# A change to a kernel

A Trainium2 kernel in Tile. Each change is traced through the code before it is run; then its result is given, and at the end why.

## The inputs

From the reference program:

~~~python
kernel_name = 'mk_macaron_d1_jaxref_r8_9a9d88'
~~~

The reference program's inputs, by name, type and shape:

~~~text
L0_attn_X: float32 [16, 256, 256]
L0_attn_Wq: float32 [256, 512]
L0_attn_Wk: float32 [256, 256]
L0_attn_Wv: float32 [256, 256]
L0_attn_Wo: float32 [512, 256]
L0_ffn_w_norm: float32 [256]
L0_ffn_w_router: float32 [256, 32]
L0_ffn_w_gate: float32 [32, 256, 176]
L0_ffn_w_up: float32 [32, 256, 176]
L0_ffn_w_down: float32 [32, 176, 256]
L0_ffn_sw_gate: float32 [256, 704]
L0_ffn_sw_up: float32 [256, 704]
L0_ffn_sw_down: float32 [704, 256]
L0_ffn_w_shared_gate: float32 [256, 1]
~~~

## The kernel

This version passes the check below.

~~~python
from contextlib import ExitStack
import numpy as np
import concourse.bass as bass
import concourse.tile as tile
from concourse import mybir
from concourse._compat import with_exitstack
F32 = mybir.dt.float32
BF16 = mybir.dt.bfloat16
I32 = mybir.dt.int32
AF = mybir.ActivationFunctionType
ALU = mybir.AluOpType
AX = mybir.AxisListType
PSUM = bass.MemoryType.PSUM
DRAM = bass.MemoryType.DRAM
P = 128
NB, T, C = 16, 256, 256
NTOK = NB * T
NT = NTOK // P
GT = 4
NG = NT // GT
GW = GT * P
NH, NKV, HD = 16, 8, 32
E, TOPK, F = 32, 4, 176
FH = F // 2
FS = 704
FC = [(0, 128), (128, 128), (256, 128), (384, 128), (512, 128), (640, 64)]
CAP = 128
LN_EPS = 1e-5
RMS_EPS = 1e-6
SOFTCAP = 50.0
QK_SCALE = 256.0 ** -0.5
TINY = float(np.finfo(np.float32).tiny)
XW = C + E
_COLS = {}
_n = 0
for _name, _w in [("ident", P), ("rot", P), ("cos", T), ("sin", T), ("triu", P), ("iota", CAP),
                  ("ustrict", NT), ("last", P), ("slot", 1), ("spare", 1), ("base", 1)]:
    _COLS[_name] = (_n, _w)
    _n += _w
NCONST = _n
def _constants():
    k = np.zeros((P, NCONST), np.float32)
    def put(name, value):
        o, w = _COLS[name]
        k[: value.shape[0], o : o + w] = value
    put("ident", np.eye(P))
    rot = np.zeros((P, P))
    for h in range(P // HD):
        for d in range(HD // 2):
            rot[h * HD + d + HD // 2, h * HD + d] = -1.0
            rot[h * HD + d, h * HD + d + HD // 2] = 1.0
    put("rot", rot)
    inv = (1.0 / np.float32(10000.0) ** (np.arange(0, HD, 2).astype(np.float32) / np.float32(HD))).astype(np.float32)
    freqs = np.arange(T, dtype=np.float32)[:, None] * inv[None, :]
    emb = np.concatenate([freqs, freqs], -1)
    put("cos", np.tile(np.cos(emb).T, (P // HD, 1)))
    put("sin", np.tile(np.sin(emb).T, (P // HD, 1)))
    put("triu", np.triu(np.ones((P, P))))
    put("iota", np.tile(np.arange(CAP) + 0.5, (P, 1)))
    put("ustrict", np.triu(np.ones((NT, NT)), 1))
    last = np.zeros((NT, P))
    last[NT - 1] = 1.0
    put("last", last)
    p = np.arange(P)[:, None]
    put("slot", p + 0.5)
    put("spare", p + NTOK - P)
    put("base", p * P)
    return k
@with_exitstack
def macaron_kernel(ctx: ExitStack, tc: tile.TileContext, X, Wq, Wk, Wv, Wo, w_norm, w_router, w_gate, w_up,
                   w_down, sw_gate, sw_up, sw_down, w_shared_gate, consts, out):
    nc = tc.nc
    xf = X.rearrange("b t c -> (b t) c")
    of = out.rearrange("b t c -> (b t) c")
    cpool = ctx.enter_context(tc.tile_pool(name="consts", bufs=1))
    dram = ctx.enter_context(tc.tile_pool(name="dram", bufs=1, space=DRAM))
    stat = ctx.enter_context(tc.tile_pool(name="stat", bufs=4))
    rows = ctx.enter_context(tc.tile_pool(name="rows", bufs=3))
    ps2 = ctx.enter_context(tc.tile_pool(name="ps2", bufs=2, space=PSUM))
    ps1 = ctx.enter_context(tc.tile_pool(name="ps1", bufs=2, space=PSUM))
    kc = cpool.tile([P, NCONST], F32, name="kc")
    nc.sync.dma_start(kc, consts)
    def const(name, parts=P):
        o, w = _COLS[name]
        return kc[:parts, o : o + w]
    ident, rot = const("ident"), const("rot")
    cosb = const("cos").unsqueeze(1).to_broadcast([P, 2, T])
    sinb = const("sin").unsqueeze(1).to_broadcast([P, 2, T])
    slot = const("slot")
    triu = cpool.tile([P, P], BF16, name="triu")
    nc.vector.tensor_copy(triu, const("triu"))
    zero = cpool.tile([P, XW], F32, name="zero")
    nc.gpsimd.memset(zero, 0.0)
    eps_ln = cpool.tile([P, 1], F32, name="eps_ln")
    nc.gpsimd.memset(eps_ln, LN_EPS)
    eps_rms = cpool.tile([P, 1], F32, name="eps_rms")
    nc.gpsimd.memset(eps_rms, RMS_EPS)
    wnorm = cpool.tile([P, C], F32, name="wnorm")
    nc.sync.dma_start(wnorm, w_norm.partition_broadcast(P))
    wr = cpool.tile([P, 2, E + 1], F32, name="wr")
    nc.sync.dma_start(wr[:, :, 0:E], w_router.rearrange("(c p) e -> p c e", p=P))
    nc.sync.dma_start(wr[:, :, E : E + 1], w_shared_gate.rearrange("(c p) e -> p c e", p=P))
    x = cpool.tile([P, NT, C], F32, name="x")
    for g in range(NG):
        nc.sync.dma_start(
            x[:, g * GT : (g + 1) * GT, :], xf[g * GW : (g + 1) * GW, :].rearrange("(t p) c -> p t c", p=P)
        )
    swg = cpool.tile([P, 2, FS], F32, name="swg")
    nc.sync.dma_start(swg, sw_gate.rearrange("(c p) f -> p c f", p=P))
    swu = cpool.tile([P, 2, FS], F32, name="swu")
    nc.sync.dma_start(swu, sw_up.rearrange("(c p) f -> p c f", p=P))
    swd = cpool.tile([P, len(FC), C], F32, name="swd")
    nc.sync.dma_start(swd[:, 0:5, :], sw_down[0:640, :].rearrange("(c p) d -> p c d", p=P))
    nc.sync.dma_start(swd[0:64, 5, :], sw_down[640:FS, :])
    wq = cpool.tile([P, 2, 2, 2, P], F32, name="wq")
    for c in range(2):
        for m in range(2):
            for s in range(2):
                nc.sync.dma_start(
                    wq[:, c, m, s].rearrange("p (i d) -> p i d", d=HD),
                    Wq[c * P : (c + 1) * P, m * 256 : (m + 1) * 256]
                    .rearrange("p (i s d) -> p s i d", s=2, d=HD)[:, s],
                )
    wk = cpool.tile([P, 2, C], F32, name="wk")
    nc.sync.dma_start(wk, Wk.rearrange("(c p) d -> p c d", p=P))
    wv = cpool.tile([P, 2, C], F32, name="wv")
    nc.sync.dma_start(wv, Wv.rearrange("(c p) d -> p c d", p=P))
    wo = cpool.tile([P, 2, 2, C], F32, name="wo")
    for m in range(2):
        for i in range(4):
            nc.sync.dma_start(
                wo[HD * i : HD * (i + 1), m],
                Wo.rearrange("(m i s d) c -> m i d s c", m=2, i=4, s=2)[m, i],
            )
    ones = cpool.tile([P, HD], F32, name="ones")
    nc.gpsimd.memset(ones, 1.0)
    xnT = cpool.tile([P, 2, NTOK], F32, name="xnT")
    mask = cpool.tile([P, E, NT], BF16, name="mask")
    gate = cpool.tile([P, NT], F32, name="gate")
    xtab, acc = [], []
    for n in range(2):
        xt_ = dram.tile([NTOK + CAP, XW], F32, name=f"xtab{n}")
        nc.sync.dma_start(xt_[NTOK:, :], zero)
        ac_ = dram.tile([NTOK + CAP, C], F32, name=f"acc{n}")
        r = (NTOK + CAP) // P
        nc.sync.dma_start(
            ac_.rearrange("(p r) d -> p r d", r=r), zero[:, 0:C].unsqueeze(1).to_broadcast([P, r, C])
        )
        xtab.append(xt_)
        acc.append(ac_)
    def moments(g):
        mv = stat.tile([P, GT, 2], F32, name="mv")
        for t in range(GT):
            st = stat.tile([P, 6], F32, name="st")
            nc.vector.bn_stats(st, x[:, g * GT + t, :])
            nc.vector.bn_aggr(mv[:, t, :], st)
        s1 = stat.tile([P, GT], F32, name="s1")
        nc.scalar.activation(s1, mv[:, :, 1], AF.Sqrt, bias=eps_ln)
        nc.vector.reciprocal(s1, s1)
        return mv, s1
    def route(n, g):
        mv, s1 = moments(g)
        s2 = stat.tile([P, GT], F32, name="s2")
        nc.vector.tensor_mul(s2, s1, s1)
        nc.vector.tensor_mul(s2, s2, mv[:, :, 1])
        nc.scalar.activation(s2, s2, AF.Sqrt, bias=eps_rms)
        nc.vector.reciprocal(s2, s2)
        xr = rows.tile([P, GT, XW], F32, name="xr", bufs=2)
        yield
        for t in range(GT):
            i = g * GT + t
            h = rows.tile([P, C], F32, name="h")
            nc.vector.tensor_scalar(h, x[:, i, :], mv[:, t, 0:1], s1[:, t : t + 1], ALU.subtract, ALU.mult)
            nc.vector.scalar_tensor_tensor(xr[:, t, 0:C], h, s2[:, t : t + 1], wnorm, ALU.mult, ALU.mult)
            nc.vector.scalar_tensor_tensor(x[:, i, :], h, 0.5, x[:, i, :], ALU.mult, ALU.add)
            pt = ps1.tile([P, 2, P], F32, tag="mm", name="pt")
            for c in range(2):
                nc.tensor.transpose(pt[:, c, :], xr[:, t, c * P : (c + 1) * P], ident)
            nc.scalar.copy(xnT[:, :, i * P : (i + 1) * P], pt)
            pl = ps1.tile([P, E + 1], F32, tag="mm", name="pl")
            for c in range(2):
                nc.tensor.matmul(
                    pl, lhsT=xnT[:, c, i * P : (i + 1) * P], rhs=wr[:, c, :], start=(c == 0), stop=(c == 1)
                )
            lg = stat.tile([P, E + 1], F32, name="lg")
            nc.vector.tensor_copy(lg, pl)
            nc.vector.tensor_copy(gate[:, i : i + 1], lg[:, E : E + 1])
            top = stat.tile([P, 8], F32, name="top")
            nc.vector.max(top, lg[:, 0:E])
            nmax = stat.tile([P, 1], F32, name="nmax")
            nc.vector.tensor_scalar_mul(nmax, top[:, 0:1], -1.0)
            ex = stat.tile([P, E], F32, name="ex")
            tot = stat.tile([P, 1], F32, name="tot")
            nc.scalar.activation(ex, lg[:, 0:E], AF.Exp, bias=nmax, accum_out=tot)
            nc.vector.reciprocal(tot, tot)
            pr = stat.tile([P, E + 4], F32, name="pr")
            nc.vector.memset(pr[:, E : E + 4], -1.0)
            nc.vector.tensor_scalar_mul(ex, ex, tot)
            nc.vector.scalar_tensor_tensor(pr[:, 0:E], ex, TINY, ex, ALU.is_ge, ALU.mult)
            nc.vector.max(top, pr[:, 0:E])
            nc.vector.memset(top[:, TOPK:8], -1.0)
            hit = stat.tile([P, E + 4], F32, name="hit")
            nc.vector.match_replace(hit, top, pr, 2.0)
            nc.vector.tensor_single_scalar(mask[:, :, i], hit[:, 0:E], 1.5, ALU.is_gt)
            nc.gpsimd.tensor_copy(xr[:, t, C:XW], pr[:, 0:E])
            yield
        nc.sync.dma_start(xtab[n][g * GW : (g + 1) * GW, :].rearrange("(t p) c -> p t c", p=P), xr)
    def slots(pool, idx):
        EG = 8
        iota = const("iota", NT).unsqueeze(1).to_broadcast([NT, EG, CAP])
        for q in range(E // EG):
            pc = ps2.tile([P, EG, P], F32, tag="big", name="pc")
            for e in range(EG):
                nc.tensor.matmul(pc[:NT, e, :], lhsT=mask[:, q * EG + e, :], rhs=triu, start=True, stop=True)
            cum = pool.tile([NT, EG, P + 1], F32, name="cum")
            nc.scalar.copy(cum[:, :, 0:P], pc[:NT])
            cnt = pool.tile([NT, EG], F32, name="cnt")
            nc.vector.tensor_copy(cnt, cum[:, :, P - 1])
            px = ps1.tile([P, EG], F32, tag="mm", name="px")
            nc.tensor.matmul(px[:NT, :], lhsT=const("ustrict", NT), rhs=cnt, start=True, stop=True)
            lo = pool.tile([NT, EG], F32, name="lo")
            nc.vector.tensor_copy(lo, px[:NT, :])
            hi = pool.tile([NT, EG], F32, name="hi")
            nc.vector.tensor_add(hi, lo, cnt)
            pn = ps1.tile([P, EG], F32, tag="mm", name="pn")
            nc.tensor.matmul(pn, lhsT=const("last", NT), rhs=hi, start=True, stop=True)
            empty = pool.tile([P, EG], F32, name="empty")
            nc.vector.tensor_scalar(empty, pn, slot, const("spare"), ALU.is_le, ALU.mult)
            nc.vector.tensor_add(cum[:, :, 0:P], cum[:, :, 0:P], lo.unsqueeze(2).to_broadcast([NT, EG, P]))
            nc.vector.tensor_copy(cum[:, :, P : P + 1], const("base", NT).unsqueeze(1).to_broadcast([NT, EG, 1]))
            sel = pool.tile([NT, EG, CAP], F32, name="sel")
            nc.vector.tensor_tensor(sel, iota, lo.unsqueeze(2).to_broadcast([NT, EG, CAP]), ALU.is_ge)
            past = pool.tile([NT, EG, CAP], F32, name="past")
            nc.vector.tensor_tensor(past, iota, hi.unsqueeze(2).to_broadcast([NT, EG, CAP]), ALU.is_ge)
            nc.gpsimd.tensor_sub(sel, sel, past)
            row = pool.tile([P, EG], F32, name="row")
            for e0 in range(0, EG, 3):
                ne = min(3, EG - e0)
                pa = ps1.tile([P, 3, P + 1], F32, tag="mm", name="pa")
                for e in range(ne):
                    nc.tensor.matmul(pa[:, e, :], lhsT=sel[:, e0 + e, :], rhs=cum[:, e0 + e, :], start=True, stop=True)
                le = pool.tile([P, 3, P], F32, name="le")
                nc.vector.tensor_single_scalar(le[:, :ne, :], pa[:, :ne, 0:P], slot, ALU.is_le)
                nc.vector.tensor_reduce(row[:, e0 : e0 + ne], le[:, :ne, :], AX.X, ALU.add)
                nc.vector.tensor_add(row[:, e0 : e0 + ne], row[:, e0 : e0 + ne], pa[:, :ne, P])
            nc.vector.tensor_add(idx[:, q * EG : (q + 1) * EG], row, empty)
    def shared(pool, g, sg):
        act = pool.tile([P, len(FC), GW], F32, name="act", bufs=2)
        cols = slice(g * GW, (g + 1) * GW)
        for k, (f0, fw) in enumerate(FC):
            pg = ps2.tile([P, 2, GW], F32, tag="big", name="pg")
            for s, w in enumerate((swg, swu)):
                for c in range(2):
                    nc.tensor.matmul(
                        pg[:fw, s, :], lhsT=w[:, c, f0 : f0 + fw], rhs=xnT[:, c, cols], start=(c == 0), stop=(c == 1)
                    )
            si = pool.tile([P, GW], F32, name="si", bufs=2)
            nc.scalar.activation(si[:fw, :], pg[:fw, 0, :], AF.Silu)
            nc.vector.tensor_mul(act[:fw, k, :], si[:fw, :], pg[:fw, 1, :])
        for t in range(GT):
            i = g * GT + t
            po = ps1.tile([P, C], F32, tag="mm", name="po")
            for k, (f0, fw) in enumerate(FC):
                nc.tensor.matmul(
                    po, lhsT=act[:fw, k, t * P : (t + 1) * P], rhs=swd[:fw, k, :], start=(k == 0),
                    stop=(k == len(FC) - 1),
                )
            nc.vector.scalar_tensor_tensor(x[:, i, :], po, sg[:, i : i + 1], x[:, i, :], ALU.mult, ALU.add)
    def expert(pool, n, e, idx):
        wgu = pool.tile([P, 2, 2, F], F32, name="wgu", bufs=4)
        nc.sync.dma_start(wgu[:, 0], w_gate[e].rearrange("(c p) f -> p c f", p=P))
        nc.sync.dma_start(wgu[:, 1], w_up[e].rearrange("(c p) f -> p c f", p=P))
        wd = pool.tile([FH, 2, C], F32, name="wd", bufs=4)
        nc.sync.dma_start(wd, w_down[e].rearrange("(c p) d -> p c d", p=FH))
        xg = pool.tile([P, XW], F32, name="xg", bufs=4)
        nc.gpsimd.indirect_dma_start(
            out=xg, out_offset=None, in_=xtab[n],
            in_offset=bass.IndirectOffsetOnAxis(ap=idx[:, e : e + 1], axis=0),
            bounds_check=NTOK + CAP - 1, oob_is_err=True,
        )
        pt = ps1.tile([P, 2, P], F32, tag="mm", name="pte")
        for c in range(2):
            nc.tensor.transpose(pt[:, c, :], xg[:, c * P : (c + 1) * P], ident)
        xgT = pool.tile([P, 2, P], F32, name="xgT", bufs=2)
        nc.scalar.copy(xgT, pt)
        pg = ps1.tile([P, 2, 2, P], F32, tag="aux", name="pge")
        for s in range(2):
            for k in range(2):
                for c in range(2):
                    nc.tensor.matmul(
                        pg[:FH, s, k, :], lhsT=wgu[:, s, c, k * FH : (k + 1) * FH], rhs=xgT[:, c, :],
                        start=(c == 0), stop=(c == 1),
                    )
        si = pool.tile([FH, 2, P], F32, name="sie", bufs=2)
        nc.scalar.activation(si, pg[:FH, 0], AF.Silu)
        nc.vector.tensor_mul(si, si, pg[:FH, 1])
        po = ps1.tile([P, C], F32, tag="aux", name="poe")
        for k in range(2):
            nc.tensor.matmul(po, lhsT=si[:, k, :], rhs=wd[:, k, :], start=(k == 0), stop=(k == 1))
        y = pool.tile([P, C], F32, name="y", bufs=3)
        nc.vector.tensor_scalar(y, po, xg[:, C + e : C + e + 1], 0.5, ALU.mult, ALU.mult)
        nc.gpsimd.indirect_dma_start(
            out=acc[n], out_offset=bass.IndirectOffsetOnAxis(ap=idx[:, e : e + 1], axis=0),
            in_=y, in_offset=None, bounds_check=NTOK + CAP - 1, oob_is_err=True, compute_op=ALU.add,
        )
    def experts_and_shared(n):
        with tc.tile_pool(name=f"ffn{n}", bufs=2) as pool:
            idx = pool.tile([P, E], I32, name="idx", bufs=1)
            sg = pool.tile([P, NT], F32, name="sg", bufs=1)
            with tc.tile_pool(name=f"slots{n}", bufs=1) as sp:
                slots(sp, idx)
            nc.scalar.activation(sg, gate, AF.Sigmoid)
            nc.vector.tensor_scalar_mul(sg, sg, 0.5)
            per = -(-E // (NG - 1))
            for g in range(NG):
                shared(pool, g, sg)
                for e in range(g * per, min(E, (g + 1) * per)):
                    expert(pool, n, e, idx)
    def add_experts(pool, n, g, bufs):
        a = pool.tile([P, GT, C], F32, name="a", bufs=bufs)
        nc.sync.dma_start(a, acc[n][g * GW : (g + 1) * GW, :].rearrange("(t p) c -> p t c", p=P))
        nc.gpsimd.tensor_add(x[:, g * GT : (g + 1) * GT, :], x[:, g * GT : (g + 1) * GT, :], a)
    def project(pool, g, made):
        add_experts(pool, 0, g, 1)
        mv, s1 = moments(g)
        hT = pool.tile([P, 2, GW], F32, name="hT", bufs=1)
        v = pool.tile([P, GT, NKV, HD], F32, name="v", bufs=2)
        qT = pool.tile([P, 2, 2, GW], F32, name="qT", bufs=2)
        kT = pool.tile([P, 2, GW], F32, name="kT", bufs=2)
        made.extend([qT, kT, v])
        yield
        for t in range(GT):
            h = rows.tile([P, C], F32, name="h")
            nc.vector.tensor_scalar(
                h, x[:, g * GT + t, :], mv[:, t, 0:1], s1[:, t : t + 1], ALU.subtract, ALU.mult
            )
            pt = ps1.tile([P, 2, P], F32, tag="mm", name="pta")
            for c in range(2):
                nc.tensor.transpose(pt[:, c, :], h[:, c * P : (c + 1) * P], ident)
            nc.vector.tensor_copy(hT[:, :, t * P : (t + 1) * P], pt)
            pv = ps1.tile([P, C], F32, tag="mm", name="pv")
            for c in range(2):
                nc.tensor.matmul(
                    pv, lhsT=hT[:, c, t * P : (t + 1) * P], rhs=wv[:, c, :], start=(c == 0), stop=(c == 1)
                )
            nc.vector.tensor_copy(v[:, t], pv.rearrange("p (h d) -> p h d", d=HD))
            yield
        for m in range(2):
            parts = [(kT[:, m, :], wk[:, :, m * P : (m + 1) * P])]
            parts += [(qT[:, m, s, :], wq[:, :, m, s, :]) for s in range(2)]
            for dst, weights in parts:
                pq = ps2.tile([P, 2, GW], F32, tag="big", name="pq")
                for c in range(2):
                    nc.tensor.matmul(
                        pq[:, 0, :], lhsT=weights[:, c, :], rhs=hT[:, c, :], start=(c == 0), stop=(c == 1)
                    )
                q0 = pool.tile([P, GW], F32, name="q0", bufs=2)
                nc.scalar.copy(q0, pq[:, 0, :])
                nc.tensor.matmul(pq[:, 1, :], lhsT=rot, rhs=q0, start=True, stop=True)
                qs = pool.tile([P, 2, T], F32, name="qs", bufs=2)
                nc.vector.tensor_mul(qs, pq[:, 1, :].rearrange("p (b t) -> p b t", t=T), sinb)
                qc = pool.tile([P, 2, T], F32, name="qc", bufs=2)
                nc.gpsimd.tensor_mul(qc, q0.rearrange("p (b t) -> p b t", t=T), cosb)
                nc.vector.tensor_add(dst.rearrange("p (b t) -> p b t", t=T), qs, qc)
                yield
    def attention(pool, g, qT, kT, v, others):
        def scores(b, m):
            t0 = b * T
            pa = pool.tile([P, 4, 2, T], F32, name="pa", bufs=2)
            pb = pool.tile([P, 4, 2, P], F32, name="pb", bufs=2)
            for dst, k0, w in ((pa, 0, T), (pb, P, P)):
                for i0 in (0, 2):
                    sc = ps2.tile([P, 2, 2 * T], F32, tag="big", name="sc")
                    for j in range(2):
                        r = slice(HD * (i0 + j), HD * (i0 + j + 1))
                        nc.tensor.matmul(
                            sc[:, j, 0 : 2 * w].rearrange("p (s t) -> p s t", s=2),
                            lhsT=kT[r, m, t0 + k0 : t0 + k0 + P], rhs=qT[r, m, :, t0 + T - w : t0 + T],
                            start=True, stop=True,
                        )
                    part = dst[:, i0 : i0 + 2].rearrange("p j s t -> p j (s t)")
                    nc.scalar.activation(part, sc[:, :, 0 : 2 * w], AF.Tanh, scale=QK_SCALE / SOFTCAP)
                    nc.scalar.activation(part, part, AF.Exp, scale=SOFTCAP)
                    diag = dst[:, i0 : i0 + 2, :, 0:P].rearrange("p j s t -> p (j s) t")
                    nc.gpsimd.affine_select(
                        out=diag, in_=diag, compare_op=ALU.is_ge, fill=0.0,
                        base=0, pattern=[[0, 4], [1, P]], channel_multiplier=-1,
                    )
            return pa, pb
        yT = [None]
        def values(b, m, pa, pb):
            if m == 0:
                yT[0] = pool.tile([P, 2, 2, T], F32, name="yT", bufs=2)
            y = ps1.tile([P, 2, T], F32, tag="aux", name="y")
            den = ps1.tile([P, 2, T], F32, tag="aux", name="den")
            for late in range(2):
                for dst in (y, den):
                    for i in range(4):
                        r = slice(HD * i, HD * (i + 1))
                        w = ones if dst is den else v[:, 2 * b + late, 4 * m + i, :]
                        if late:
                            nc.tensor.matmul(dst[r, :, P:T], lhsT=w, rhs=pb[:, i], start=False, stop=True)
                        else:
                            nc.tensor.matmul(dst[r], lhsT=w, rhs=pa[:, i], start=True, stop=False)
            dT = pool.tile([P, 2 * T // HD, HD], F32, name="dT", bufs=1)
            nc.vector.transpose(dT.rearrange("p n d -> p (n d)"), den.rearrange("p s t -> p (s t)"))
            rc = stat.tile([P, 2 * T // HD, 1], F32, name="rc")
            nc.vector.reciprocal(rc, dT[:, :, 0:1])
            rb = pool.tile([P, 2 * T // HD, HD], F32, name="rb", bufs=1)
            nc.vector.transpose(rb, rc.to_broadcast([P, 2 * T // HD, HD]))
            nc.vector.tensor_mul(
                yT[0][:, m].rearrange("p s t -> p (s t)"), y.rearrange("p s t -> p (s t)"),
                rb.rearrange("p n d -> p (n d)"),
            )
        def project_out(b):
            for qh in range(2):
                t = g * GT + 2 * b + qh
                po = ps1.tile([P, C], F32, tag="mm", name="poa")
                for c in range(4):
                    nc.tensor.matmul(
                        po, lhsT=yT[0][:, c // 2, c % 2, qh * P : (qh + 1) * P], rhs=wo[:, c // 2, c % 2, :],
                        start=(c == 0), stop=(c == 3),
                    )
                nc.vector.tensor_add(x[:, t, :], po, x[:, t, :])
        ahead = []
        units = [(b, m) for b in range(2) for m in range(2)]
        for u in units + [None]:
            if u is not None:
                ahead.append((u, scores(*u)))
            if len(ahead) > 1 or u is None:
                (b, m), pab = ahead.pop(0)
                values(b, m, *pab)
                if m == 1:
                    project_out(b)
            for work in others:
                for _ in range(4):
                    next(work, None)
        run(*others)
    def run(*works):
        for work in works:
            for _ in work:
                pass
    for g in range(NG):
        run(route(0, g))
    experts_and_shared(0)
    with tc.tile_pool(name="attn", bufs=1) as pool:
        made = []
        run(project(pool, 0, made))
        for g in range(NG):
            ready, made, others = made, [], []
            if g + 1 < NG:
                others.append(project(pool, g + 1, made))
            if g:
                others.append(route(1, g - 1))
            attention(pool, g, *ready, others)
        run(route(1, NG - 1))
    experts_and_shared(1)
    with tc.tile_pool(name="last", bufs=2) as pool:
        for g in range(NG):
            add_experts(pool, 1, g, 2)
            nc.sync.dma_start(
                of[g * GW : (g + 1) * GW, :].rearrange("(t p) c -> p t c", p=P), x[:, g * GT : (g + 1) * GT, :]
            )
_INS = ["L0_attn_X", "L0_attn_Wq", "L0_attn_Wk", "L0_attn_Wv", "L0_attn_Wo", "L0_ffn_w_norm", "L0_ffn_w_router",
        "L0_ffn_w_gate", "L0_ffn_w_up", "L0_ffn_w_down", "L0_ffn_sw_gate", "L0_ffn_sw_up", "L0_ffn_sw_down",
        "L0_ffn_w_shared_gate"]
def kernel(**inputs):
    import concourse.bacc as bacc
    from concourse.bass_utils import run_bass_kernel_spmd
    nc = bacc.Bacc("TRN2", target_bir_lowering=False, num_devices=1)
    arrays, args = {}, []
    given = {name: np.ascontiguousarray(inputs[name]) for name in _INS}
    given["constants"] = _constants()
    for name, a in given.items():
        arrays[f"in_{name}"] = a
        args.append(nc.dram_tensor(f"in_{name}", a.shape, mybir.dt.from_np(a.dtype), kind="ExternalInput").ap())
    args.append(nc.dram_tensor("out_0", (NB, T, C), F32, kind="ExternalOutput").ap())
    with tile.TileContext(nc) as tc:
        macaron_kernel(tc, *args)
    return run_bass_kernel_spmd(nc, [arrays], core_ids=[0]).results[0]["out_0"]
~~~

## The check

Each version is built for the chip and then run in the instruction-level simulator with its race detector on. The run must end, and the outputs must be finite and agree with the reference within bounds. A version can fail by a data race, a semaphore race, a deadlock, NaN or inf, wrong values, a read of memory that it has not written, or a refusal by the build. The simulator fills memory that was never written with NaN and refuses most reads of bytes that still belong to an earlier tile. Tile gives a tile its slot at its first write; tiles of one tag take their slots in the order in which the code first writes them, while other ready work may be reordered; a deadlock over slots is found when the kernel is built. The race detector takes semaphore waits and drains, with what follows from them, as order. Queue order serves between TensorE's matmuls and transposes, except in the row-tile case below; on another engine it does not order a compute instruction's write after an earlier compute instruction's read, whatever the distance. It also counts as data races, when nothing orders them, two engines on one PSUM bank and 32-partition quadrant, reads included; two matmuls from different row tiles of one tiling mode into one bank and quadrant; and two Pool instructions in which different Q7 cores both read or both write the same 16 partitions, the cores being counted from each operand's start partition. A wait on an engine's compute instruction covers its earlier compute instructions. Most reads of SBUF or PSUM bytes last written under another tensor's name are refused, padding included.

## Change 1, to the kernel above

~~~diff
--- before.py
+++ after.py
@@ -31,9 +31,10 @@
 QK_SCALE = 256.0 ** -0.5
 TINY = float(np.finfo(np.float32).tiny)
 XW = C + E
+AHEAD = 4000
 _COLS = {}
 _n = 0
-for _name, _w in [("ident", P), ("rot", P), ("cos", T), ("sin", T), ("triu", P), ("iota", CAP),
+for _name, _w in [("ident", P), ("cos", T), ("sin", T), ("triu", P), ("iota", CAP),
                   ("ustrict", NT), ("last", P), ("slot", 1), ("spare", 1), ("base", 1)]:
     _COLS[_name] = (_n, _w)
     _n += _w
@@ -44,17 +45,12 @@
         o, w = _COLS[name]
         k[: value.shape[0], o : o + w] = value
     put("ident", np.eye(P))
-    rot = np.zeros((P, P))
-    for h in range(P // HD):
-        for d in range(HD // 2):
-            rot[h * HD + d + HD // 2, h * HD + d] = -1.0
-            rot[h * HD + d, h * HD + d + HD // 2] = 1.0
-    put("rot", rot)
     inv = (1.0 / np.float32(10000.0) ** (np.arange(0, HD, 2).astype(np.float32) / np.float32(HD))).astype(np.float32)
     freqs = np.arange(T, dtype=np.float32)[:, None] * inv[None, :]
     emb = np.concatenate([freqs, freqs], -1)
     put("cos", np.tile(np.cos(emb).T, (P // HD, 1)))
-    put("sin", np.tile(np.sin(emb).T, (P // HD, 1)))
+    sign = np.where(np.arange(HD) < HD // 2, -1.0, 1.0)
+    put("sin", np.tile(np.sin(emb).T * sign[:, None], (P // HD, 1)))
     put("triu", np.triu(np.ones((P, P))))
     put("iota", np.tile(np.arange(CAP) + 0.5, (P, 1)))
     put("ustrict", np.triu(np.ones((NT, NT)), 1))
@@ -76,14 +72,14 @@
     dram = ctx.enter_context(tc.tile_pool(name="dram", bufs=1, space=DRAM))
     stat = ctx.enter_context(tc.tile_pool(name="stat", bufs=4))
     rows = ctx.enter_context(tc.tile_pool(name="rows", bufs=3))
-    ps2 = ctx.enter_context(tc.tile_pool(name="ps2", bufs=2, space=PSUM))
+    banks = [None]
     ps1 = ctx.enter_context(tc.tile_pool(name="ps1", bufs=2, space=PSUM))
     kc = cpool.tile([P, NCONST], F32, name="kc")
     nc.sync.dma_start(kc, consts)
     def const(name, parts=P):
         o, w = _COLS[name]
         return kc[:parts, o : o + w]
-    ident, rot = const("ident"), const("rot")
+    ident = const("ident")
     cosb = const("cos").unsqueeze(1).to_broadcast([P, 2, T])
     sinb = const("sin").unsqueeze(1).to_broadcast([P, 2, T])
     slot = const("slot")
@@ -209,7 +205,7 @@
         EG = 8
         iota = const("iota", NT).unsqueeze(1).to_broadcast([NT, EG, CAP])
         for q in range(E // EG):
-            pc = ps2.tile([P, EG, P], F32, tag="big", name="pc")
+            pc = banks[0].tile([P, EG, P], F32, tag="big", name="pc")
             for e in range(EG):
                 nc.tensor.matmul(pc[:NT, e, :], lhsT=mask[:, q * EG + e, :], rhs=triu, start=True, stop=True)
             cum = pool.tile([NT, EG, P + 1], F32, name="cum")
@@ -248,7 +244,7 @@
         act = pool.tile([P, len(FC), GW], F32, name="act", bufs=2)
         cols = slice(g * GW, (g + 1) * GW)
         for k, (f0, fw) in enumerate(FC):
-            pg = ps2.tile([P, 2, GW], F32, tag="big", name="pg")
+            pg = banks[0].tile([P, 2, GW], F32, tag="big", name="pg")
             for s, w in enumerate((swg, swu)):
                 for c in range(2):
                     nc.tensor.matmul(
@@ -304,7 +300,11 @@
             in_=y, in_offset=None, bounds_check=NTOK + CAP - 1, oob_is_err=True, compute_op=ALU.add,
         )
     def experts_and_shared(n):
-        with tc.tile_pool(name=f"ffn{n}", bufs=2) as pool:
+        with (
+            tc.tile_pool(name=f"ffn{n}", bufs=2) as pool,
+            tc.tile_pool(name=f"ps2{n}", bufs=2, space=PSUM, reuse_waits="tile") as ps2,
+        ):
+            banks[0] = ps2
             idx = pool.tile([P, E], I32, name="idx", bufs=1)
             sg = pool.tile([P, NT], F32, name="sg", bufs=1)
             with tc.tile_pool(name=f"slots{n}", bufs=1) as sp:
@@ -349,19 +349,17 @@
             parts = [(kT[:, m, :], wk[:, :, m * P : (m + 1) * P])]
             parts += [(qT[:, m, s, :], wq[:, :, m, s, :]) for s in range(2)]
             for dst, weights in parts:
-                pq = ps2.tile([P, 2, GW], F32, tag="big", name="pq")
+                pq = ps1.tile([P, GW], F32, tag="mm", name="pq")
                 for c in range(2):
-                    nc.tensor.matmul(
-                        pq[:, 0, :], lhsT=weights[:, c, :], rhs=hT[:, c, :], start=(c == 0), stop=(c == 1)
-                    )
-                q0 = pool.tile([P, GW], F32, name="q0", bufs=2)
-                nc.scalar.copy(q0, pq[:, 0, :])
-                nc.tensor.matmul(pq[:, 1, :], lhsT=rot, rhs=q0, start=True, stop=True)
+                    nc.tensor.matmul(pq, lhsT=weights[:, c, :], rhs=hT[:, c, :], start=(c == 0), stop=(c == 1))
                 qs = pool.tile([P, 2, T], F32, name="qs", bufs=2)
-                nc.vector.tensor_mul(qs, pq[:, 1, :].rearrange("p (b t) -> p b t", t=T), sinb)
+                nc.vector.stream_shuffle(
+                    pq, qs.rearrange("p b t -> p (b t)"), [(d + HD // 2) % HD for d in range(HD)]
+                )
                 qc = pool.tile([P, 2, T], F32, name="qc", bufs=2)
-                nc.gpsimd.tensor_mul(qc, q0.rearrange("p (b t) -> p b t", t=T), cosb)
-                nc.vector.tensor_add(dst.rearrange("p (b t) -> p b t", t=T), qs, qc)
+                nc.vector.tensor_mul(qc, pq.rearrange("p (b t) -> p b t", t=T), cosb)
+                nc.gpsimd.tensor_mul(qs, qs, sinb)
+                nc.gpsimd.tensor_add(dst.rearrange("p (b t) -> p b t", t=T), qs, qc)
                 yield
     def attention(pool, g, qT, kT, v, others):
         def scores(b, m):
@@ -369,22 +367,26 @@
             pa = pool.tile([P, 4, 2, T], F32, name="pa", bufs=2)
             pb = pool.tile([P, 4, 2, P], F32, name="pb", bufs=2)
             for dst, k0, w in ((pa, 0, T), (pb, P, P)):
-                for i0 in (0, 2):
-                    sc = ps2.tile([P, 2, 2 * T], F32, tag="big", name="sc")
-                    for j in range(2):
-                        r = slice(HD * (i0 + j), HD * (i0 + j + 1))
+                sc = psc.tile([P, 4, 2 * T], F32, tag="sc", name="sc")
+                with tc.high_priority(AHEAD):
+                    for i in range(4):
+                        r = slice(HD * i, HD * (i + 1))
                         nc.tensor.matmul(
-                            sc[:, j, 0 : 2 * w].rearrange("p (s t) -> p s t", s=2),
+                            sc[:, i, 0 : 2 * w].rearrange("p (s t) -> p s t", s=2),
                             lhsT=kT[r, m, t0 + k0 : t0 + k0 + P], rhs=qT[r, m, :, t0 + T - w : t0 + T],
                             start=True, stop=True,
                         )
-                    part = dst[:, i0 : i0 + 2].rearrange("p j s t -> p j (s t)")
-                    nc.scalar.activation(part, sc[:, :, 0 : 2 * w], AF.Tanh, scale=QK_SCALE / SOFTCAP)
+                n = 2 * T // w
+                for i0 in range(0, 4, n):
+                    part = dst[:, i0 : i0 + n].rearrange("p j s t -> p j (s t)")
+                    nc.scalar.activation(part, sc[:, i0 : i0 + n, 0 : 2 * w], AF.Tanh, scale=QK_SCALE / SOFTCAP)
+                for i0 in range(0, 4, n):
+                    part = dst[:, i0 : i0 + n].rearrange("p j s t -> p j (s t)")
                     nc.scalar.activation(part, part, AF.Exp, scale=SOFTCAP)
-                    diag = dst[:, i0 : i0 + 2, :, 0:P].rearrange("p j s t -> p (j s) t")
+                    diag = dst[:, i0 : i0 + n, :, 0:P].rearrange("p j s t -> p (j s) t")
                     nc.gpsimd.affine_select(
                         out=diag, in_=diag, compare_op=ALU.is_ge, fill=0.0,
-                        base=0, pattern=[[0, 4], [1, P]], channel_multiplier=-1,
+                        base=0, pattern=[[0, 2 * n], [1, P]], channel_multiplier=-1,
                     )
             return pa, pb
         yT = [None]
@@ -393,15 +395,19 @@
                 yT[0] = pool.tile([P, 2, 2, T], F32, name="yT", bufs=2)
             y = ps1.tile([P, 2, T], F32, tag="aux", name="y")
             den = ps1.tile([P, 2, T], F32, tag="aux", name="den")
-            for late in range(2):
-                for dst in (y, den):
-                    for i in range(4):
-                        r = slice(HD * i, HD * (i + 1))
-                        w = ones if dst is den else v[:, 2 * b + late, 4 * m + i, :]
-                        if late:
-                            nc.tensor.matmul(dst[r, :, P:T], lhsT=w, rhs=pb[:, i], start=False, stop=True)
-                        else:
-                            nc.tensor.matmul(dst[r], lhsT=w, rhs=pa[:, i], start=True, stop=False)
+            def product(dst, i, late):
+                r = slice(HD * i, HD * (i + 1))
+                w = ones if dst is den else v[:, 2 * b + late, 4 * m + i, :]
+                if late:
+                    return nc.tensor.matmul(dst[r, :, P:T], lhsT=w, rhs=pb[:, i], start=False, stop=True)
+                return nc.tensor.matmul(dst[r], lhsT=w, rhs=pa[:, i], start=True, stop=False)
+            with tc.high_priority(AHEAD):
+                for late in range(2):
+                    for dst in (y, den):
+                        lead = product(dst, 3, late)
+                        with tc.issue_after(lead.ins):
+                            for i in range(3):
+                                product(dst, i, late)
             dT = pool.tile([P, 2 * T // HD, HD], F32, name="dT", bufs=1)
             nc.vector.transpose(dT.rearrange("p n d -> p (n d)"), den.rearrange("p s t -> p (s t)"))
             rc = stat.tile([P, 2 * T // HD, 1], F32, name="rc")
@@ -443,7 +449,10 @@
     for g in range(NG):
         run(route(0, g))
     experts_and_shared(0)
-    with tc.tile_pool(name="attn", bufs=1) as pool:
+    with (
+        tc.tile_pool(name="attn", bufs=1) as pool,
+        tc.tile_pool(name="psc", bufs=1, space=PSUM, reuse_waits="tile") as psc,
+    ):
         made = []
         run(project(pool, 0, made))
         for g in range(NG):
~~~

### Trace

1. The hunks in order.
- `AHEAD = 4000` is added. `rot` leaves the constant table, and the `sin` column gets a sign per head dimension.
- The outer `ps2` pool becomes the holder `banks = [None]`, and `slots` and `shared` take `big` tiles from `banks[0]`.
- `experts_and_shared` opens `ps2{n}` (PSUM, two slots, `reuse_waits="tile"`).
- `project`: `pq` becomes one bank of tag `mm`. A shuffle replaces the `rot` matmul, and `q0` goes.
- `scores`: `sc` becomes [P,4,512] from `psc` with one slot. The matmuls get priority, and the activations and `affine_select` are regrouped.
- `values`: head 3 leads each group of products, under `issue_after`.
- The attention block opens `psc`.

2. PSUM space. `ps1` has `mm` and `aux`, two slots each. The largest `mm` tile is now `pq`, 512 × 4 = 2048 bytes, exactly one bank; `pge` is 2×2×128×4 = 2048. That makes 4 banks. `ps2{n}` holds `pc` or `pg` of 4096 bytes, two slots, 4 banks. `psc` holds 4×512×4 = 8192 bytes, one slot, 4 banks. `ps2{n}` closes before `psc` opens and the reverse, so the peak is 8 banks of 8. It fits exactly.

3. Is `banks[0]` ever None or a closed pool when used? `slots` and `shared` are called only inside `experts_and_shared`, after `banks[0] = ps2`. `project` no longer uses it, and `route` uses only `ps1`. `scores` refers to `psc`, a local of the enclosing function bound before `attention` is called. `slots{n}` opens after `ps2{n}` and closes before it, so the nesting holds.

4. Does the rotation keep its value? The old matmul gave out[d] = -q[d+16] for d < 16 and q[d-16] for d ≥ 16. The mask `(d + HD // 2) % HD` gives 16..31, 0..15, which is its own inverse, so reading it as source-of-destination or the reverse makes no difference. The sign is -1 for d < 16 and +1 beyond, and multiplies `sin` per row, tiled four times over 32 rows. So d=0 gives -q[16]·sin, d=15 gives -q[31]·sin, d=31 gives q[15]·sin. A 32-entry mask acts within each 32-partition quadrant, and one head is one quadrant. The value is the same.

5. Operands of the new `project` lines. `stream_shuffle(pq, qs..., mask)` names the PSUM tile first. If the first operand were the output, `qs` would be read unwritten. The diff uses `qs` afterwards as the result and `pq` again as the projection, so only source-then-destination makes the lines coherent; the printed lines do not show the builder's signature. VectorE may read PSUM, and the output is fp32 in SBUF. `tensor_mul(qc, pq, cosb)` has one PSUM input. The two GpSimd lines touch only `qs`, `qc`, `sinb` and `dst`, all SBUF, so the ban on GpSimd in PSUM is kept.

6. Order among those. `qs` is written by VectorE, multiplied in place on GpSimd, then read by the add on GpSimd. All start at partition 0, so each Q7 core keeps its own 16 partitions, and Tile adds the waits. `pq` has two VectorE readers and no ScalarE reader; its bank is reused by a later `mm` tile only after both. `qs` and `qc` rotate over two slots, each released by the GpSimd add.

7. Row tiles in `scores`. `lhsT=kT[r...]` with r = 32i makes row tile i. The output `sc[:, i, 0 : 2 * w]` begins at 2048·i bytes, so row tile i has bank i alone: for w=256 it fills 512 columns, for w=128 the first 256. Could two row tiles meet in one bank across tiles? Bank i always sees row tile i, and the next `sc` waits for the ScalarE readers of the last. The Trainium skill's PSUM page names different row tiles in one bank as the hazard; this layout keeps them apart. On first use after `ps20`, the bank's former users are the full-height `pg` matmuls, already read by ScalarE and VectorE; tile release orders the new write after those reads.

8. The regrouped reads. For `pa`, n = 512//256 = 2: i0 = 0, 2; `part` is [P,2,512] against `sc[:, i0:i0+2, 0:512]`. For `pb`, n = 4: i0 = 0 only; `part` is [P,4,256] against `sc[:, 0:4, 0:256]`. Only written columns are read. Both give 1024 elements. While tanh reads banks 0 and 1, could TensorE write them? The next `sc` has one slot and waits for every reader. The diagonal view for `pa` is [P,4,128] (j step 512 = 2×256, mergeable) with pattern `[0, 4]`; for `pb` it is [P,8,128] with `[0, 8]`. All heads are masked as before.

9. `values`. Order is now head 3, then 0, 1, 2. Each uses full contraction rows and output quadrant i, so there is one row tile. `start=True` clears bank × quadrant i only, so head 0's start does not clear head 3's bits. Each late product adds to columns P:T of a quadrant whose early product came first, kept by the dependency on the same bytes and by TensorE order. `lead` waits for the later `affine_select`; heads 0 to 2 still have their own tracked dependencies. The NoSync edges run from lead to followers and cannot form a cycle.

10. Deadlock. Can raised priority with one `sc` slot lock? Follow unit 2: the `pa` tanh needs the slot freed by `values` of unit 0; the `pb` matmuls need `sc` freed by that tanh. So `values` of unit 0 precedes the unit 2 `pb` matmuls in the dependency chain, and it needs unit 0's finished `pa`, `pb` and `aux` slots freed by VectorE. No step of it needs `sc`. `y` then `den` take `aux` in code order, and `pq` on `mm` is freed by VectorE without needing a later `mm` tile. The chain ends.

11. SBUF shrinks by `rot` and two `q0` slots, so no sum is needed.

12. Weighing. No fault came out. The riskiest new access is the four-row-tile write into `sc`, closed by `sc[:, i, 0 : 2 * w]` giving each row tile its own bank; next is the builder-side argument order of `stream_shuffle` and `reuse_waits`. The forecast is a pass.

Verdict before the run: it passes the check (chance of passing: 86 in 100).

### Result

The version read memory that it had not written, or went out of bounds.

~~~text
RuntimeError: Attempt to read data for sbuf tensor qs_3387 (id: 654) accessed memory that's potentially conflicting with
  - wd_3018 (line 269, id: 602)
  - wd_3201 (line 269, id: 627)
~~~

## Trying a fix

The message refuses a read of `qs_3387`: its bytes still belong to `wd_3018` and `wd_3201`, the expert weights of `ffn0`, whose space the `attn` pool reuses. In `project`, `qs` is allocated and first touched by `stream_shuffle(pq, qs...)`. The other printed VectorE builders taking positional operands name the destination first. Read that way, the shuffle takes the unwritten `qs` as source and overwrites the projection in `pq`. Step 5 named this outcome but chose the opposite order because it alone made the lines coherent; the message points to the destination-first order, a likely reading since the signature is not printed. A repair has to make `pq` the source and `qs` the destination. Filling `qs` beforehand would only hide the read and still destroy `pq`. No second shuffle is printed.

~~~diff
--- before.py
+++ after.py
@@ -355,5 +355,5 @@
                 qs = pool.tile([P, 2, T], F32, name="qs", bufs=2)
                 nc.vector.stream_shuffle(
-                    pq, qs.rearrange("p b t -> p (b t)"), [(d + HD // 2) % HD for d in range(HD)]
+                    qs.rearrange("p b t -> p (b t)"), pq, [(d + HD // 2) % HD for d in range(HD)]
                 )
                 qc = pool.tile([P, 2, T], F32, name="qc", bufs=2)
~~~

With the operands exchanged, the shuffle writes all 512 columns of `qs` before GpSimd multiplies them, and `pq` survives for the cosine product. The mask is its own inverse, so the values hold. No tile or space total changes. The remaining risks are the unprinted signature and a fault in `scores` or `values` that this early stop hid; a pass is still the likelier outcome. Chance of passing: 74 in 100.

The patched version passed the check.

The run confirms the operand order: with `qs` first and `pq` second the version passes, though it was not run on a chip. The patch cures the fault, because the shuffle now writes `qs` from the projection. It adds no wait and gives up no part of the change. No other shuffle is printed. The pass covers the hunks in `scores` and `values` only as part of the whole; no run tested them alone.

## Why change 1 failed

The deciding rule is that `stream_shuffle` takes its output first and its input second. It comes from the refused read together with the passing run, which differs only in exchanging the two operands. Before the change, `nc.scalar.copy(q0, pq[:, 0, :])` and the `rot` matmul had written everything that the products with `cosb` and `sinb` read.

A chip would be harmed too: by the code's own dataflow, q and k would be built from leftover bytes.

The trace in hindsight. Step 5 went wrong. It asked the right question, noting that if the first operand were the output "`qs` would be read unwritten", then closed it with "only source-then-destination makes the lines coherent". That assumed the change was correct in order to show it correct.

Calls such as `nc.vector.transpose(rb, rc.to_broadcast(...))` and `nc.vector.tensor_copy(v[:, t], ...)` put the destination first. Together with the absence of any write to `qs` before the shuffle, they made the failure the likelier reading. Step 12 listed the argument order as second in risk and still forecast a pass.

Step 5's "the output is fp32 in SBUF" was false for the same reason: the shuffle's output was `pq`, in PSUM. Step 6 inherited the error in saying "`qs` is written by VectorE", and in giving `pq` "two VectorE readers", since the shuffle wrote it. Step 4's rotation arithmetic describes the patched version only. Step 10's claim that unit 2's `pa` tanh needs the slot freed by `values` of unit 0 matches two `pa` slots and stands.

To carry over. When a change introduces an instruction the kernel has not used before, such as `stream_shuffle`, compare its operand order with the destination-first calls around it, and confirm that each fresh tile's first access is a write.
